# A change to a kernel

A Trainium2 kernel in raw Bass. Each change is traced through the code before it is run; then its result is given, and at the end why.

## The inputs

From the reference program:

~~~python
kernel_name = 'mk_conv_seq_d4_conv_nchw16_r2_0ba20d'
~~~

The reference program's inputs, by name, type and shape:

~~~text
x: float32 [1, 16, 64, 64]
L0_conv_style: float32 [1, 16, 64, 64]
L1_conv_pn_g: float32 [1024]
L1_conv_pn_b: float32 [1024]
L1_conv_Wqk_p: float32 [1024, 2048]
L1_conv_Wv_p: float32 [1024, 1024]
L1_conv_conv_p_w: float32 [128, 1, 3, 3]
L1_conv_conv_p_b: float32 [128]
L1_conv_Wout_p: float32 [1024, 1024]
L1_conv_pln_g: float32 [1024]
L1_conv_pln_b: float32 [1024]
L1_conv_Wqk_w: float32 [1024, 2048]
L1_conv_wn_g: float32 [16384]
L1_conv_wn_b: float32 [16384]
L1_conv_Wv_w: float32 [16384, 1024]
L1_conv_conv_w_w: float32 [128, 1, 3, 3]
L1_conv_conv_w_b: float32 [128]
L1_conv_Wout_w: float32 [1024, 16384]
L2_conv_w1: float32 [16, 16, 3, 3]
L2_conv_b1: float32 [16]
L2_conv_w2: float32 [16, 16, 3, 3]
L2_conv_b2: float32 [16]
L3_conv_pn_g: float32 [1024]
L3_conv_pn_b: float32 [1024]
L3_conv_Wqk_p: float32 [1024, 2048]
L3_conv_Wv_p: float32 [1024, 1024]
L3_conv_conv_p_w: float32 [128, 1, 3, 3]
L3_conv_conv_p_b: float32 [128]
L3_conv_Wout_p: float32 [1024, 1024]
L3_conv_pln_g: float32 [1024]
L3_conv_pln_b: float32 [1024]
L3_conv_Wqk_w: float32 [1024, 2048]
L3_conv_wn_g: float32 [16384]
L3_conv_wn_b: float32 [16384]
L3_conv_Wv_w: float32 [16384, 1024]
L3_conv_conv_w_w: float32 [128, 1, 3, 3]
L3_conv_conv_w_b: float32 [128]
L3_conv_Wout_w: float32 [1024, 16384]
~~~

## The kernel

This version passes the check below. Parts that the changes do not touch are left out, as marked.

~~~python
from contextlib import ExitStack
import numpy as np
import concourse.bass as bass
from concourse import mybir
F32 = mybir.dt.float32
ALU = mybir.AluOpType
ACT = mybir.ActivationFunctionType
AX = mybir.AxisListType
P = 128
C, IMG = 16, 64
HEADS = 8
XM = P // C
NX8 = IMG // XM
WIN = 32
NWIN = (IMG // WIN) ** 2
TOK = (IMG // XM) ** 2
PD = XM * XM * C
KT = PD // P
WD = WIN * WIN * C
SLOT = 2048
QUARTER = 4
HALF = 8
TURN = 2 * HALF
BANK = 512
EPS = 1e-5
SCALE = float(P) ** -0.5
OFF = -1e30
N_QKP, N_VP, N_QKW, N_OUTP = PD * 2 * PD // (P * SLOT), PD * PD // (P * SLOT), PD * 2 * PD // (P * SLOT), PD * PD // (P * SLOT)
N_VW, N_OUTW = WD * PD // (P * SLOT), PD * WD // (P * SLOT)
S_QKP = 0
S_VP = S_QKP + N_QKP
S_QKW = S_VP + N_VP
S_OUTP = S_QKW + N_QKW
S_VW = S_OUTP + N_OUTP
S_OUTW = S_VW + N_VW
PER_LAYER = S_OUTW + N_OUTW
TURNS = N_VW // TURN
GROUP = PD // P
N_QUARTERS = S_VW // QUARTER
N_HALVES = (N_VW + N_OUTW) // HALF
assert TURNS * TURN == N_VW == N_OUTW and HALF == GROUP and N_QUARTERS == TURN // QUARTER + 2
LAST_CUTS = (0, 4, 6, 7, 8)
CONST = {}
_at = 0
for _name, _n in (("ident", P), ("ones", P), ("blur_y", P), ("blur_x", 2 * IMG), ("pool", 32), ("mask_p", TOK),
                  ("mask_w", 32), ("spread", P), ("repeat", P), ("band", 3 * XM), ("edge", 2)):
    CONST[_name] = (_at, _n)
    _at += _n
N_CONST = _at
V_WNG, V_WNB, V_PNG, V_PNB, V_PLG, V_PLB, V_CPB, V_CWB, V_CPW, V_CWW = 0, 128, 256, 264, 272, 280, 288, 289, 290, 299
N_VEC = 308
N_SMALL = N_VEC - V_PNG
N_L2 = 2 * 9 * C + 2
def constants():
    c = np.zeros((P, N_CONST), np.float32)
    def put(name, a):
        c[:a.shape[0], CONST[name][0]:CONST[name][0] + a.shape[1]] = a
    p = np.arange(P)
    put("ident", np.eye(P))
    put("ones", np.ones((P, P)))
    g = np.exp(-0.5 * ((np.arange(13) - 6.0) / 2.0) ** 2)
    g /= g.sum()
    blur = np.zeros((IMG, IMG))
    for y in range(IMG):
        for k in range(13):
            s = abs(y + k - 6)
            blur[y, 2 * (IMG - 1) - s if s >= IMG else s] += g[k]
    put("blur_y", np.kron(np.eye(2), blur.T))
    halves = blur.T.reshape(IMG, NX8, 2, 4).transpose(2, 0, 1, 3).reshape(2, IMG, 32)
    put("blur_x", np.concatenate([np.kron(np.eye(2), h) for h in halves], 1))
    put("pool", np.equal.outer(p // 64 * C + p % C, np.arange(32)) / 16.0)
    t = np.arange(TOK)
    win, place = t // 32 * 2 + t // 4 % 2, t // 8 % 4 * 4 + t % 4
    put("mask_p", np.where(np.equal.outer(np.tile(win, 2), win), 0.0, OFF))
    q = np.arange(32)
    put("mask_w", np.where(np.equal.outer(q // 4, q // 4), 0.0, OFF))
    put("spread", np.tile(np.equal.outer(q, place // 2 * 4 + win), (1, 2)))
    put("repeat", np.equal.outer(np.arange(C), p % C))
    put("band", np.concatenate([np.equal.outer(p // C + 1 - dx, np.arange(XM)) for dx in range(3)], 1))
    put("edge", np.stack([p // C == XM - 1, p // C == 0], 1))
    return c
def build(nc, images, const, window_gains, small, l2w, quarters, halves, out, windows_last):
    with ExitStack() as ctx:
        def sb(name, *shape):
            return ctx.enter_context(nc.sbuf_tensor(name, list(shape), F32))
        def sem(name):
            return ctx.enter_context(nc.semaphore(name))
        ring = sb("ring", P, TURN * SLOT)
        extra = sb("extra", P, QUARTER * SLOT)
        cst = sb("cst", P, N_CONST)
        vec = sb("vec", P, 2, N_VEC)
        image = sb("image", P, IMG + 2, NX8 + 2)
        hidden = sb("hidden", P, IMG + 2, NX8 + 2)
        area = [sb(f"area{i}", P, 512) for i in range(10)]
        l2 = sb("l2", C, N_L2)
# ... lines 96 to 101 left out
        py = sb("py", P, 16, NX8)
# ... lines 103 to 106 left out
        v_pad = sb("v_pad", P, 163, 5)
        conv_p = sb("conv_p", P, 160, 5)
        wv_pad = sb("wv_pad", P, 27, 3)
        conv_w = sb("conv_w", P, 24, 3)
        soft = sb("soft", P, 3, 4)
        wqk_t = sb("wqk_t", P, 2, 32)
# ... lines 113 to 119 left out
        wf_t = sb("wf_t", P, HEADS, 32)
        zeros = sb("zeros", P, P)
        warm = sb("warm", P, 2)
        bank = [ctx.enter_context(nc.psum_tensor(f"bank{i}", [P, BANK], F32)) for i in range(8)]
        def cc(name, rows=P):
            a, n = CONST[name]
            return cst[0:rows, a:a + n]
        ident, ones = cc("ident"), cc("ones")
        pixels = image[:, 1:IMG + 1, 1:NX8 + 1]
        residual = area[9][:, :].rearrange("p (s j w) -> p s j w", s=4, w=32)
        def a3(i, n):
            return area[i][:, :].rearrange("p (a b) -> p a b", b=n)
        images_landed, const_landed, l2_landed = (sem(n) for n in ("images_landed", "const_landed", "l2_landed"))
        gains_landed, small_landed = sem("gains_landed"), sem("small_landed")
        quarter_landed = [sem(f"quarter_landed{j}") for j in range(N_QUARTERS)]
        half_landed = [sem(f"half_landed{b}") for b in range(2)]
        slots_used = sem("slots_used")
        last_landed = [sem(f"last_landed{n}") for n in range(len(LAST_CUTS) - 1)]
        last_stored = sem("last_stored")
        pads_zeroed = sem("pads_zeroed")
        dve_step = sem("dve_step")
        (squared, blurred_y, blurred_y2, blur_copied, blur2_copied, field_ready, mean_sq, l0_var, l0_std, l0_done,
         vec_turned, vec_copied, l2_repeated, l2_rep_copied, taps_built, image_turned) = (sem(n) for n in (
             "squared", "blurred_y", "blurred_y2", "blur_copied", "blur2_copied", "field_ready", "mean_sq",
# ... lines 144 to 161 left out
        staged, group_copied, group_turned, group_added = (sem(n) for n in (
            "staged", "group_copied", "group_turned", "group_added"))
# ... lines 164 to 167 left out
        l0_part = front[:, C * IMG:2 * C * IMG].rearrange("p (s n) -> p s n", s=2)
        l0_blur = front[:, 2 * C * IMG:2 * C * IMG + 4 * BANK].rearrange("p (s n) -> p s n", s=2)
        out_rows = extra[0:IMG, 0:2 * BANK]
        def quarter_of(j):
            at = None if j in (0, N_QUARTERS - 1) else (j - 1) * QUARTER * SLOT
            return extra[:, :] if at is None else ring[:, at:at + QUARTER * SLOT]
        def slot_of(s):
            if s < S_VW:
                return quarter_of(s // QUARTER)[:, s % QUARTER * SLOT:(s % QUARTER + 1) * SLOT]
            at = (s - S_VW) % TURN * SLOT
            return ring[:, at:at + SLOT]
        def used(L, s):
            return L * PER_LAYER + s
        def added(L, g=0):
            return L * (2 + 2 * TURNS) + 2 + g
        LAST = WIN - 4
        block = ctx.enter_context(nc.Block())
        @block.sync
        def _(sp):
            sp.dma_start(l0_in[:, :, :], images).then_inc(images_landed, 16)
            sp.dma_start(cst[:, :], const).then_inc(const_landed, 16)
            def load_quarter(L, j):
                sp.dma_start(quarter_of(j), quarters[L * N_QUARTERS + j]).then_inc(quarter_landed[j], 16)
            def load_half(L, t, b, lo=0, hi=HALF):
                sp.dma_start(ring[:, (b * HALF + lo) * SLOT:(b * HALF + hi) * SLOT],
                             halves[t * 2 + (L * N_HALVES + b)][:, lo * SLOT:hi * SLOT]).then_inc(half_landed[b], 16)
            for L in range(2):
                load_quarter(L, 0)
                for j in range(1, N_QUARTERS - 1):
                    if L:
                        sp.wait_ge(slots_used, used(L, -HALF if j < 3 else 0))
                    elif j == N_QUARTERS - 2:
                        sp.wait_ge(image_turned, 1)
                    load_quarter(L, j)
                sp.wait_ge(slots_used, used(L, QUARTER))
                load_quarter(L, N_QUARTERS - 1)
                sp.wait_ge(slots_used, used(L, 2 * QUARTER))
                load_half(L, 0, 0, 0, QUARTER)
                sp.wait_ge(slots_used, used(L, 3 * QUARTER))
                load_half(L, 0, 0, QUARTER, HALF)
                sp.wait_ge(slots_used, used(L, 5 * QUARTER))
                load_half(L, 0, 1)
                with sp.Fori(1, 2 * TURNS - L) as t:
                    for b in range(2):
                        sp.wait_ge(slots_used, t * TURN + (used(L, S_VW) + b * HALF - HALF))
                        load_half(L, t, b)
            t = 2 * TURNS - 1
            sp.wait_ge(slots_used, used(1, S_VW) + t * TURN - HALF)
            load_half(1, t, 0)
            for n, landed in enumerate(last_landed):
                lo, hi = LAST_CUTS[n], LAST_CUTS[n + 1]
                sp.wait_ge(slots_used, used(1, S_VW) + t * TURN - HALF + hi)
                sp.dma_start(ring[:, (HALF + lo) * SLOT:(HALF + hi) * SLOT],
                             halves[2 * N_HALVES - 1][:, lo * SLOT:hi * SLOT]).then_inc(landed, 16)
            sp.wait_ge(last_copied, 1)
            sp.dma_start(windows_last, area[5][:, :]).then_inc(last_stored, 16)
            sp.wait_ge(last_stored, 16)
            sp.wait_ge(rows_stored, 16 * 2)
        @block.tensor
        def _(pe):
            mm = nc.tensor.matmul
            def turn(dst, src, rows=P):
                return mm(dst, src, ident[0:rows, 0:rows], start=True, stop=True)
            def quarter_there(L, s):
                if s % QUARTER == 0:
                    pe.wait_ge(quarter_landed[s // QUARTER], 16 * (L + 1))
            def half_there(L, t, b):
                fills = (N_HALVES // 2 + 1, N_HALVES // 2)[b]
                pe.wait_ge(half_landed[b], t * 16 + 16 * (L * fills + (2, 1)[b]))
            pe.wait_ge(const_landed, 16)
            pe.wait_ge(images_landed, 16)
            for pair in range(8):
                m = mm(bank[pair // 4][:, pair % 4 * P:pair % 4 * P + P], l0_in[:, 2 * pair:2 * pair + 2, :].rearrange("p c x -> p (c x)"),
# ... lines 241 to 254 left out
                        m = mm(bank[dst][xh * 64:xh * 64 + 64, pair * 64:pair * 64 + 64],
                               l0_blur[:, sq, pair * P + img * 64:pair * P + img * 64 + 64], blur_x[:, xh, :], start=True, stop=True)
                m.then_inc(field_ready, 1)
            for xh in range(2):
                m = mm(bank[4][xh * 64:xh * 64 + 64, :], ident[0:IMG, 0:IMG],
                       l0_in[0:IMG].rearrange("p c (a h b) -> p c a h b", h=2, b=4)[:, :, :, xh, :], start=True, stop=True)
            m.then_inc(field_ready, 1)
            pe.wait_ge(gains_landed, 16)
            for i in range(4):
                turn(bank[2][:, i * P:(i + 1) * P], area[0][:, i * P:(i + 1) * P])
            pe.wait_ge(small_landed, 16)
            turn(bank[3][:, 0:2 * N_SMALL], area[1][0:2 * N_SMALL, 0:P], rows=2 * N_SMALL).then_inc(vec_turned, 1)
            pe.wait_ge(l0_done, 1)
            for x8 in range(NX8):
# ... lines 269 to 273 left out
            for L in range(2):
# ... lines 275 to 291 left out
                if L == 0:
                    pe.wait_ge(l2_landed, 16)
                    mm(bank[7][:, 0:N_L2], cc("repeat", C), l2[:, :], start=True, stop=True).then_inc(l2_repeated, 1)
                fl = a3(0, TOK)
                pe.wait_ge(fl_ready, L + 1)
                for s in range(S_QKP, S_VP):
                    quarter_there(L, s)
                    w = slot_of(s).rearrange("p (m h b d) -> p m b h d", m=2, b=2, d=P)
                    for m2 in range(2):
                        for b in range(2):
                            m = mm(bank[4 + m2][b * 64:b * 64 + 64, :], fl[:, s - S_QKP, :], w[:, m2, b], start=(s == S_QKP), stop=(s == S_VP - 1))
                    m.then_inc(slots_used, 1)
                for s in range(S_VP, S_QKW):
                    quarter_there(L, s)
                    w = slot_of(s).rearrange("p (t h b d) -> p t b h d", t=2, b=2, d=P)
                    for t in range(2):
                        kt = 2 * (s - S_VP) + t
                        for b in range(2):
                            m = mm(bank[6][b * 64:b * 64 + 64, :], fl[:, kt, :], w[:, t, b], start=(kt == 0), stop=(kt == KT - 1))
                    m.then_inc(slots_used, 1)
                def qk_of_windows(lo, hi):
                    for s in range(lo, hi):
                        quarter_there(L, s)
                        w = slot_of(s)
                        for j in range(4):
                            m = mm(bank[7][32 * j:32 * j + 32, :], pooled_n[:, s - S_QKW, :], w[:, j * BANK:(j + 1) * BANK],
                                   start=(s == S_QKW), stop=(s == S_OUTP - 1))
                        m.then_inc(slots_used, 1)
                    return m
                for n, (src, copied) in enumerate(((4, q_copied), (5, k_copied), (6, v_copied))):
# ... lines 322 to 349 left out
                m.then_inc(attn_ready, 1)
                pe.wait_ge(wqkt_copied, L + 1)
                mm(bank[3][0:32, 256:288], wqk_t[:, 0, :], wqk_t[:, 1, :], start=True, stop=True).then_inc(wscores_ready, 1)
                pe.wait_ge(pf_ready, L + 1)
                for s in range(S_OUTP, S_VW):
                    quarter_there(L, s)
                    w = slot_of(s).rearrange("p (t f n) -> p t f n", t=2, f=2)
                    for t in range(2):
                        h = 2 * (s - S_OUTP) + t
                        for f in range(2):
                            m = mm(bank[4][f * 64:f * 64 + 64, :], a3(8, TOK)[:, h, :], w[:, t, f], start=(h == 0), stop=(h == HEADS - 1))
                    m.then_inc(slots_used, 1)
                pe.wait_ge(nds_ready, L + 1)
                turn(bank[3][0:32, 288:320], ww[:, 2, :], rows=32)
                mm(bank[3][:, 320:321], cc("spread", 32), wstat[:, 4:5], start=True, stop=True).then_inc(nds_turned, 1)
                pe.wait_ge(outp_scaled, L + 1)
                for s8 in range(4):
                    m = turn(bank[5][:, s8 * P:s8 * P + P], area[5][:, s8 * P:s8 * P + P])
                m.then_inc(outp_turned, 1)
                mm(bank[0][:, :], zeros[:, :], area[9][:, :], start=True, stop=False)
                with pe.Fori(0, TURNS) as i:
                    for k in range(TURN):
                        if k % HALF == 0:
                            pe.wait_ge(staged, i * 2 + (2 * TURNS * L + k // 8 + 1))
                            half_there(L, i, k // HALF)
                        w = slot_of(S_VW + k).rearrange("p (j n) -> p j n", j=4)
                        for j in range(4):
                            at = k % 8 * 8 + j // 2 * 4
                            m = mm(bank[0][32 * j:32 * j + 4, :], stage[:, k // 8, at:at + 4], w[:, j], start=False, stop=False)
                        m.then_inc(slots_used, 1)
                mm(bank[0][:, :], zeros[:, :], area[9][:, :], start=False, stop=True).then_inc(wv_ready, 1)
                pe.wait_ge(wv_copied, L + 1)
                for hl in range(4):
                    m = turn(bank[1][:, hl * P:hl * P + P], area[4][:, hl * P:hl * P + P])
                m.then_inc(wv_turned, 1)
                pe.wait_ge(wvt_ready, L + 1)
                turn(bank[2][0:32, 0:P], wv_t[:, :]).then_inc(wvr_turned, 1)
                pe.wait_ge(wvr_copied, L + 1)
                mm(bank[2][:, P:P + 32], wv_rows[:, :], nds_t[:, :], start=True, stop=True).then_inc(wattn_ready, 1)
                pe.wait_ge(wf_ready, L + 1)
                def group(i, g, onto=None):
                    for h in range(GROUP):
                        if onto is None and h == 0:
                            half_there(L, i + TURNS, g)
                        elif onto is not None and h in LAST_CUTS:
                            pe.wait_ge(last_landed[LAST_CUTS.index(h)], 16)
                        w = slot_of(S_OUTW + g * GROUP + h).rearrange("p (j n) -> p j n", j=4)
                        for j in range(4):
                            m = mm(bank[6 + g][32 * j:32 * j + 32, :], wf_t[:, h, :], w[:, j],
                                   start=(h == 0 and onto is None), stop=(h == GROUP - 1))
                        m.then_inc(slots_used, 1)
                    return m
                def turn_group(copied, g):
                    pe.wait_ge(group_copied, copied)
                    for s8 in range(4):
                        m = turn(bank[4 + g][:, s8 * P:s8 * P + P], area[4 + g][:, s8 * P:s8 * P + P])
                    m.then_inc(group_turned, 1)
# ... lines 407 to 411 left out
                    def conv(n, src, dst):
                        def rows(dy, dx8):
                            return src[:, dy:dy + IMG, 1 + dx8:1 + dx8 + NX8]
                        mm(dst[:, :], taps[:, n, 0, :], rows(0, 0), start=True, stop=False)
                        for dy in range(3):
                            mm(dst[0:32, :], taps_edge[:, n, dy, 0, :], rows(dy, -1), start=False, stop=False)
                            mm(dst[96:128, :], taps_edge[:, n, dy, 1, :], rows(dy, 1), start=False, stop=False)
                        mm(dst[:, :], taps[:, n, 1, :], rows(1, 0), start=False, stop=False)
                        return mm(dst[:, :], taps[:, n, 2, :], rows(2, 0), start=False, stop=True)
# ... lines 421 to 437 left out
        @block.scalar
        def _(act):
            sc = nc.scalar
            act.dma_start(area[0][:, :], window_gains).then_inc(gains_landed, 16)
            act.dma_start(area[1][0:2 * N_SMALL, 0:P], small).then_inc(small_landed, 16)
            act.dma_start(l2[:, :], l2w).then_inc(l2_landed, 16)
            act.wait_ge(pads_zeroed, 1)
            sc.activation(warm[:, 0:1], zeros[:, 0:1], ACT.Sqrt)
            act.wait_ge(blurred_y, 1)
# ... lines 447 to 499 left out
                def copy_group(i, g):
                    act.wait_ge(slots_used, i * TURN + used(L, S_OUTW + GROUP * (g + 1)))
                    act.wait_ge(group_added, i * 2 + added(L, g - 1))
                    sc.copy(area[4 + g][:, :], bank[6 + g][:, :]).then_inc(group_copied, 1)
# ... lines 504 to 517 left out
        @block.gpsimd
        def _(pool):
            g = nc.gpsimd
            for buf in (image, hidden, v_pad, wv_pad, pooled_n, wf_t, taps_edge, zeros, area[9], conv_p, conv_w):
                shape = buf[tuple(slice(None) for _ in buf.shape)]
                m = g.memset(shape, 0.0)
            m.then_inc(pads_zeroed, 1)
            for L in range(2):
                vv = vec[:, L, :]
                pool.wait_ge(vec_copied, 1)
                pool.wait_ge(centered, 2 * L + 1)
                if L:
                    pool.wait_ge(wv_ready, L)
                g.tensor_tensor(a3(8, TOK), a3(0, TOK), vv[:, V_PNG:V_PNG + 8].unsqueeze(2).to_broadcast([P, 8, TOK]), ALU.mult).then_inc(gained, 1)
                pool.wait_ge(centered, 2 * L + 2)
                g.tensor_tensor(a3(7, NWIN), a3(2, NWIN), vv[:, V_WNG:V_WNG + P].unsqueeze(2).to_broadcast([P, P, NWIN]), ALU.mult).then_inc(gained_w, 1)
        @block.vector
        def _(dve):
            v = nc.vector
            steps = [0]
            def then(ins):
                steps[0] += 1
                ins.then_inc(dve_step, 1)
                dve.wait_ge(dve_step, steps[0])
# ... lines 542 to 563 left out
            v.tensor_tensor(l0_blur[:, 1, 0:BANK].rearrange("p (x8 xl c) -> p c x8 xl", xl=4, c=C),
                            work.rearrange("p (c x8 xl) -> p c x8 xl", c=C, xl=4),
                            bank[6][:, :].rearrange("p (c x8 xl) -> p c x8 xl", c=C, xl=4), ALU.add).then_inc(l0_done, 1)
            dve.wait_ge(image_turned, 1)
            dve.wait_ge(pads_zeroed, 1)
            v.tensor_copy(pixels, bank[4][:, :].rearrange("p (x y) -> p y x", x=NX8)).then_inc(image_ready, 1)
            def build_taps():
                dve.wait_ge(l2_rep_copied, 1)
                band = cc("band").rearrange("p (d x) -> p d x", d=3)
                for n in range(2):
                    w = l2_rep[:, n * 9 * C:(n + 1) * 9 * C].rearrange("p (y x c) -> p y x c", y=3, x=3)
                    for dx in range(3):
                        dst = taps[:, n] if dx == 0 else tap_tmp
                        for dy in range(3):
                            m = v.tensor_tensor(dst[:, dy, :].rearrange("p (x c) -> p x c", c=C), w[:, dy, dx, :].unsqueeze(1).to_broadcast([P, XM, C]),
                                                band[:, dx, :].unsqueeze(2).to_broadcast([P, XM, C]), ALU.mult)
                        then(m)
                        if dx:
                            then(v.tensor_tensor(taps[:, n], taps[:, n], tap_tmp[:, :, :], ALU.add))
                    for side, (dx, at) in enumerate(((0, 0), (2, C))):
                        m = v.tensor_scalar(taps_edge[:, n, :, side, at:at + C], w[:, :, dx, :], cc("edge")[:, side:side + 1], None, ALU.mult)
                then(m)
                v.tensor_copy(tap_tmp[:, 0, 0:1], taps[:, 0, 0, 0:1]).then_inc(taps_built, 1)
            def softmax(L, x, part, subtracted, exp_done, shape):
                def wide(i):
                    return part[i].unsqueeze(len(shape) - 1).to_broadcast(shape) if len(shape) == 3 else part[i].to_broadcast(shape)
                then(v.tensor_reduce(part[0], x, AX.X, ALU.max))
                v.tensor_tensor(x, x, wide(0), ALU.subtract).then_inc(subtracted, 1)
                dve.wait_ge(exp_done, L + 1)
                then(v.tensor_reduce(part[1], x, AX.X, ALU.add))
                then(v.reciprocal(part[2], part[1]))
                return v.tensor_tensor(x, x, wide(2), ALU.mult)
            for L in range(2):
# ... lines 597 to 653 left out
                for wx in range(2):
                    m = v.tensor_copy(vp[:, :, wx, 0:4, 0:4], vt[:, :, wx])
                then(m)
                dve.wait_ge(scores_ready, L + 1)
                s4 = area[4][:, 0:256].rearrange("p (h m) -> p h m", m=TOK)
                then(v.scalar_tensor_tensor(s4, bank[3][:, 0:256].rearrange("p (h m) -> p h m", m=TOK), SCALE,
                                            cc("mask_p").unsqueeze(1).to_broadcast([P, 4, TOK]), ALU.mult, ALU.add))
                softmax(L, s4, [soft[:, n, :] for n in range(3)], sub_ready, exp_ready, [P, 4, TOK]).then_inc(probs_ready, 1)
                flat = v_pad[:, :, :].rearrange("p a b -> p (a b)")
                taps9 = [4, 0, 1, 2, 3, 5, 6, 7, 8]
                for n, tap in enumerate(taps9):
                    at = (2 + tap // 3 - 1) * 5 + tap % 3 - 1
                    src = flat[:, at:at + 159 * 5].rearrange("p (a b) -> p a b", b=5)[:, :, 0:4]
                    wt = vv[:, V_CPW + tap:V_CPW + tap + 1]
                    if n == 0:
                        then(v.tensor_scalar(conv_p[:, 0:159, 0:4], src, wt, vv[:, V_CPB:V_CPB + 1], ALU.mult, ALU.add))
                    else:
                        then(v.scalar_tensor_tensor(conv_p[:, 0:159, 0:4], src, wt, conv_p[:, 0:159, 0:4], ALU.mult, ALU.add))
                cp = conv_p[:, :, :].rearrange("p (a w y) x -> p a w y x", w=2, y=5)
                ct = area[8][:, :].rearrange("p (a y w x) -> p a w y x", y=4, w=2, x=4)
                dve.wait_ge(scores_ready, L + 1)
# ... lines 675 to 679 left out
                for b in range(2):
                    m = v.tensor_tensor(both[:, b], both[:, b], bank[5 + b][:, 0:256].rearrange("p (h t) -> p h t", t=TOK), ALU.add)
                m.then_inc(pf_ready, 1)
                dve.wait_ge(wqk_turned, L + 1)
                for n in range(2):
                    m = v.tensor_copy(wqk_t[:, n, :].rearrange("p (j h w) -> p j h w", j=2, w=4),
                                      bank[7][:, :].rearrange("p (h j w) -> p j h w", j=4, w=32)[:, 2 * n:2 * n + 2, :, 0:4])
                m.then_inc(wqkt_copied, 1)
                dve.wait_ge(wscores_ready, L + 1)
                then(v.scalar_tensor_tensor(ww[:, 0, :], bank[3][0:32, 256:288], SCALE, cc("mask_w", 32), ALU.mult, ALU.add))
                then(softmax(L, ww[:, 0, :], [wstat[:, n:n + 1] for n in range(3)], wsub_ready, wexp_ready, [32, 32]))
# ... lines 691 to 702 left out
                v.tensor_copy(nds_t[:, :], bank[3][0:32, 288:320]).then_inc(nds_copied, 1)
                dve.wait_ge(slots_used, used(L, S_VW))
                v.tensor_scalar(area[5][:, :], bank[4][:, :], diag_tok[:, 0:1], None, ALU.mult).then_inc(outp_scaled, 1)
                dve.wait_ge(outp_turned, L + 1)
                part = bank[5][:, :].rearrange("p (s f y w n) -> p f w y n s", s=4, f=2, y=8, w=2)
                rows = pixels.rearrange("p (y n f) (w s) -> p f w y n s", n=4, f=2, s=4)
                for f in range(2):
                    for wx in range(2):
                        m = v.tensor_tensor(rows[:, f, wx], part[:, f, wx], rows[:, f, wx], ALU.add)
                    m.then_inc(group_added, 1)
                dve.wait_ge(wv_turned, L + 1)
                halves = bank[1][:, :].rearrange("p (h j w) -> p j h w", j=4, w=32)
                wvt = wv_t[:, :].rearrange("p (j h w) -> p j h w", j=2, w=4)
# ... lines 716 to 730 left out
                dve.wait_ge(wattn_ready, L + 1)
                v.tensor_tensor(wf_t[:, :, 0:4].rearrange("p h (y x) -> p h y x", x=2), bank[2][:, P:P + 32].rearrange("p (h y x) -> p h y x", y=2, x=2),
                                conv_w[:, :, :].rearrange("p (h y) x -> p h y x", y=3)[:, :, 0:2, 0:2], ALU.add).then_inc(wf_ready, 1)
                def add_group(i, g):
                    dve.wait_ge(group_turned, i * 2 + (2 * TURNS * L + g + 1))
                    grp = bank[4 + g][:, :].rearrange("p (s j w) -> p w j s", s=4, w=32)
                    for wy in range(2):
                        y = 1 + wy * WIN + 4 * g
                        rows = bass.ds(i * 8 + y, 4) if not isinstance(i, int) else slice(i * 8 + y, i * 8 + y + 4)
                        dst = image[:, rows, 1:1 + NX8].rearrange("p j (x s) -> p x j s", s=4)
                        m = v.tensor_tensor(dst, grp[:, 2 * wy:2 * wy + 2], dst, ALU.add)
                    m.then_inc(group_added, 1)
# ... lines 743 to 760 left out
def in_tiles(w, tiles):
    return w.reshape(-1, tiles, P, w.shape[1]).transpose(0, 2, 1, 3).reshape(-1, P, tiles * w.shape[1])
def kernel(**inputs):
    import concourse.bacc as bacc
    from concourse.bass_utils import run_bass_kernel_spmd
    def arr(name):
        return np.ascontiguousarray(inputs[name])
    nc = bacc.Bacc("TRN2", target_bir_lowering=False, num_devices=1, dynamic_dma_scratch_size=256)
    arrays = {}
    def dram(name, a):
        arrays[name] = np.ascontiguousarray(a)
        return nc.dram_tensor(name, a.shape, mybir.dt.from_np(a.dtype), kind="ExternalInput").ap()
    gains, smalls, first, rest = [], [], [], []
    for n in ("L1_conv", "L3_conv"):
        v = {k: arr(f"{n}_{k}") for k in ("pn_g", "pn_b", "pln_g", "pln_b", "conv_p_b", "conv_w_b", "conv_p_w", "conv_w_w", "wn_g", "wn_b")}
        gains += [v[k].reshape(P, P) for k in ("wn_g", "wn_b")]
        smalls += [v[k].reshape(-1, P) for k in ("pn_g", "pn_b", "pln_g", "pln_b", "conv_p_b", "conv_w_b")]
        smalls += [v[k].reshape(P, 9).T for k in ("conv_p_w", "conv_w_w")]
        first += [in_tiles(arr(f"{n}_{k}"), QUARTER * SLOT // arr(f"{n}_{k}").shape[1]) for k in ("Wqk_p", "Wv_p", "Wqk_w", "Wout_p")]
        rest += [in_tiles(arr(f"{n}_Wv_w"), HALF * SLOT // PD)]
        out_w = arr(f"{n}_Wout_w")
        rest += [in_tiles(out_w[:, at:at + SLOT], HALF) for at in range(0, WD, SLOT)]
    quarters, halves = dram("quarters", np.concatenate(first)), dram("halves", np.concatenate(rest))
    l2w = np.concatenate([arr(f"L2_conv_{k}").transpose(1, 2, 3, 0).reshape(C, 9 * C) for k in ("w1", "w2")]
                         + [arr(f"L2_conv_{k}").reshape(C, 1) for k in ("b1", "b2")], 1)
    images = dram("images", np.concatenate([arr("x")[0], arr("L0_conv_style")[0]], 1).transpose(1, 0, 2))
    const, l2 = dram("const", constants()), dram("l2w", l2w)
    window_gains, small = dram("window_gains", np.concatenate(gains, 1)), dram("small", np.concatenate(smalls))
    out = nc.dram_tensor("out", (2, WIN - 4, IMG * C), F32, kind="ExternalOutput").ap()
    windows_last = nc.dram_tensor("windows_last", (P, WIN * C), F32, kind="ExternalOutput").ap()
    build(nc, images, const, window_gains, small, l2, quarters, halves, out, windows_last)
    r = run_bass_kernel_spmd(nc, [arrays], core_ids=[0]).results[0]
    last = r["windows_last"].reshape(4, 32, WIN * C)[:, 0:NWIN].reshape(4, 2, 2, WIN, C).transpose(1, 0, 2, 3, 4).reshape(2, 4, IMG, C)
    rows = np.concatenate([r["out"].reshape(2, WIN - 4, IMG, C), last], 1)
    return np.ascontiguousarray(rows.reshape(IMG, IMG, C).transpose(2, 0, 1))[None]
~~~

## The check

Each version is built for the chip and then run in the instruction-level simulator with its race detector on. The run must end, and the outputs must be finite and agree with the reference within bounds. A version can fail by a data race, a semaphore race, a deadlock, NaN or inf, wrong values, a read of memory that it has not written, or a refusal by the build. The simulator fills memory that was never written with NaN and refuses most reads of bytes that still belong to an earlier tile.

## Change 1, to the kernel above

~~~diff
--- before.py
+++ after.py
@@ -36,17 +36,18 @@
 PER_LAYER = S_OUTW + N_OUTW
 TURNS = N_VW // TURN
 GROUP = PD // P
-N_QUARTERS = S_VW // QUARTER
-N_HALVES = (N_VW + N_OUTW) // HALF
-assert TURNS * TURN == N_VW == N_OUTW and HALF == GROUP and N_QUARTERS == TURN // QUARTER + 2
+N_HALVES = (TURN + N_VW + N_OUTW) // HALF
+assert TURNS * TURN == N_VW == N_OUTW and HALF == GROUP and S_VW == TURN + 2 * QUARTER
 LAST_CUTS = (0, 4, 6, 7, 8)
 CONST = {}
 _at = 0
-for _name, _n in (("ident", P), ("ones", P), ("blur_y", P), ("blur_x", 2 * IMG), ("pool", 32), ("mask_p", TOK),
-                  ("mask_w", 32), ("spread", P), ("repeat", P), ("band", 3 * XM), ("edge", 2)):
+for _name, _n in (("blur_y", P), ("blur_x", 2 * IMG), ("pool", 32), ("mask_p", TOK), ("band", 3 * XM), ("edge", 2),
+                  ("mask_w", 32), ("spread", P), ("repeat", P)):
     CONST[_name] = (_at, _n)
     _at += _n
 N_CONST = _at
+C_WIDE, C_LOW = CONST["pool"][0], CONST["mask_w"][0]
+LOW = 32
 V_WNG, V_WNB, V_PNG, V_PNB, V_PLG, V_PLB, V_CPB, V_CWB, V_CPW, V_CWW = 0, 128, 256, 264, 272, 280, 288, 289, 290, 299
 N_VEC = 308
 N_SMALL = N_VEC - V_PNG
@@ -56,8 +57,6 @@
     def put(name, a):
         c[:a.shape[0], CONST[name][0]:CONST[name][0] + a.shape[1]] = a
     p = np.arange(P)
-    put("ident", np.eye(P))
-    put("ones", np.ones((P, P)))
     g = np.exp(-0.5 * ((np.arange(13) - 6.0) / 2.0) ** 2)
     g /= g.sum()
     blur = np.zeros((IMG, IMG))
@@ -79,7 +78,7 @@
     put("band", np.concatenate([np.equal.outer(p // C + 1 - dx, np.arange(XM)) for dx in range(3)], 1))
     put("edge", np.stack([p // C == XM - 1, p // C == 0], 1))
     return c
-def build(nc, images, const, window_gains, small, l2w, quarters, halves, out, windows_last):
+def build(nc, images, blurs, const, const_low, window_gains, small, l2w, ends, halves, out, windows_last):
     with ExitStack() as ctx:
         def sb(name, *shape):
             return ctx.enter_context(nc.sbuf_tensor(name, list(shape), F32))
@@ -120,23 +119,25 @@
         wf_t = sb("wf_t", P, HEADS, 32)
         zeros = sb("zeros", P, P)
         warm = sb("warm", P, 2)
+        ident = sb("ident", P, P)[:, :]
+        ones = sb("ones", P, P)[:, :]
         bank = [ctx.enter_context(nc.psum_tensor(f"bank{i}", [P, BANK], F32)) for i in range(8)]
         def cc(name, rows=P):
             a, n = CONST[name]
             return cst[0:rows, a:a + n]
-        ident, ones = cc("ident"), cc("ones")
         pixels = image[:, 1:IMG + 1, 1:NX8 + 1]
         residual = area[9][:, :].rearrange("p (s j w) -> p s j w", s=4, w=32)
         def a3(i, n):
             return area[i][:, :].rearrange("p (a b) -> p a b", b=n)
-        images_landed, const_landed, l2_landed = (sem(n) for n in ("images_landed", "const_landed", "l2_landed"))
+        images_landed, blurs_landed, const_landed, l2_landed = (sem(n) for n in ("images_landed", "blurs_landed", "const_landed", "l2_landed"))
         gains_landed, small_landed = sem("gains_landed"), sem("small_landed")
-        quarter_landed = [sem(f"quarter_landed{j}") for j in range(N_QUARTERS)]
+        extra_landed = sem("extra_landed")
         half_landed = [sem(f"half_landed{b}") for b in range(2)]
         slots_used = sem("slots_used")
         last_landed = [sem(f"last_landed{n}") for n in range(len(LAST_CUTS) - 1)]
         last_stored = sem("last_stored")
         pads_zeroed = sem("pads_zeroed")
+        ident_built = sem("ident_built")
         dve_step = sem("dve_step")
         (squared, blurred_y, blurred_y2, blur_copied, blur2_copied, field_ready, mean_sq, l0_var, l0_std, l0_done,
          vec_turned, vec_copied, l2_repeated, l2_rep_copied, taps_built, image_turned) = (sem(n) for n in (
@@ -168,13 +169,10 @@
         l0_part = front[:, C * IMG:2 * C * IMG].rearrange("p (s n) -> p s n", s=2)
         l0_blur = front[:, 2 * C * IMG:2 * C * IMG + 4 * BANK].rearrange("p (s n) -> p s n", s=2)
         out_rows = extra[0:IMG, 0:2 * BANK]
-        def quarter_of(j):
-            at = None if j in (0, N_QUARTERS - 1) else (j - 1) * QUARTER * SLOT
-            return extra[:, :] if at is None else ring[:, at:at + QUARTER * SLOT]
         def slot_of(s):
-            if s < S_VW:
-                return quarter_of(s // QUARTER)[:, s % QUARTER * SLOT:(s % QUARTER + 1) * SLOT]
-            at = (s - S_VW) % TURN * SLOT
+            if s < QUARTER or S_VW - QUARTER <= s < S_VW:
+                return extra[:, s % QUARTER * SLOT:(s % QUARTER + 1) * SLOT]
+            at = (s - (QUARTER if s < S_VW else S_VW)) % TURN * SLOT
             return ring[:, at:at + SLOT]
         def used(L, s):
             return L * PER_LAYER + s
@@ -185,22 +183,32 @@
         @block.sync
         def _(sp):
             sp.dma_start(l0_in[:, :, :], images).then_inc(images_landed, 16)
-            sp.dma_start(cst[:, :], const).then_inc(const_landed, 16)
-            def load_quarter(L, j):
-                sp.dma_start(quarter_of(j), quarters[L * N_QUARTERS + j]).then_inc(quarter_landed[j], 16)
+            sp.dma_start(cst[:, 0:C_WIDE], blurs).then_inc(blurs_landed, 16)
+            def load_end(L, n):
+                sp.dma_start(extra[:, :], ends[2 * L + n]).then_inc(extra_landed, 16)
+            def load_small():
+                sp.dma_start(area[0][:, :], window_gains).then_inc(gains_landed, 16)
+                sp.dma_start(area[1][0:2 * N_SMALL, 0:P], small).then_inc(small_landed, 16)
+                sp.dma_start(cst[:, C_WIDE:C_LOW], const).then_inc(const_landed, 16)
+                sp.dma_start(cst[0:LOW, C_LOW:], const_low).then_inc(const_landed, 16)
+                sp.dma_start(l2[:, :], l2w).then_inc(l2_landed, 16)
             def load_half(L, t, b, lo=0, hi=HALF):
                 sp.dma_start(ring[:, (b * HALF + lo) * SLOT:(b * HALF + hi) * SLOT],
-                             halves[t * 2 + (L * N_HALVES + b)][:, lo * SLOT:hi * SLOT]).then_inc(half_landed[b], 16)
+                             halves[t * 2 + (L * N_HALVES + 2 + b)][:, lo * SLOT:hi * SLOT]).then_inc(half_landed[b], 16)
             for L in range(2):
-                load_quarter(L, 0)
-                for j in range(1, N_QUARTERS - 1):
-                    if L:
-                        sp.wait_ge(slots_used, used(L, -HALF if j < 3 else 0))
-                    elif j == N_QUARTERS - 2:
-                        sp.wait_ge(image_turned, 1)
-                    load_quarter(L, j)
+                load_end(L, 0)
+                if L == 0:
+                    load_small()
+                if L:
+                    sp.wait_ge(slots_used, used(L, -HALF))
+                load_half(L, -1, 0)
+                if L:
+                    sp.wait_ge(slots_used, used(L, 0))
+                else:
+                    sp.wait_ge(image_turned, 1)
+                load_half(L, -1, 1)
                 sp.wait_ge(slots_used, used(L, QUARTER))
-                load_quarter(L, N_QUARTERS - 1)
+                load_end(L, 1)
                 sp.wait_ge(slots_used, used(L, 2 * QUARTER))
                 load_half(L, 0, 0, 0, QUARTER)
                 sp.wait_ge(slots_used, used(L, 3 * QUARTER))
@@ -228,13 +236,16 @@
             mm = nc.tensor.matmul
             def turn(dst, src, rows=P):
                 return mm(dst, src, ident[0:rows, 0:rows], start=True, stop=True)
-            def quarter_there(L, s):
-                if s % QUARTER == 0:
-                    pe.wait_ge(quarter_landed[s // QUARTER], 16 * (L + 1))
             def half_there(L, t, b):
                 fills = (N_HALVES // 2 + 1, N_HALVES // 2)[b]
-                pe.wait_ge(half_landed[b], t * 16 + 16 * (L * fills + (2, 1)[b]))
-            pe.wait_ge(const_landed, 16)
+                before = 1 if t is None else (3, 2)[b]
+                pe.wait_ge(half_landed[b], (0 if t is None else t) * 16 + 16 * (L * fills + before))
+            def first_there(L, s):
+                if s in (0, S_VW - QUARTER):
+                    pe.wait_ge(extra_landed, 16 * (2 * L + (2 if s else 1)))
+                elif s in (QUARTER, QUARTER + HALF):
+                    half_there(L, None, s // HALF)
+            pe.wait_ge(blurs_landed, 16)
             pe.wait_ge(images_landed, 16)
             for pair in range(8):
                 m = mm(bank[pair // 4][:, pair % 4 * P:pair % 4 * P + P], l0_in[:, 2 * pair:2 * pair + 2, :].rearrange("p c x -> p (c x)"),
@@ -255,10 +266,12 @@
                         m = mm(bank[dst][xh * 64:xh * 64 + 64, pair * 64:pair * 64 + 64],
                                l0_blur[:, sq, pair * P + img * 64:pair * P + img * 64 + 64], blur_x[:, xh, :], start=True, stop=True)
                 m.then_inc(field_ready, 1)
+            pe.wait_ge(ident_built, 2)
             for xh in range(2):
                 m = mm(bank[4][xh * 64:xh * 64 + 64, :], ident[0:IMG, 0:IMG],
                        l0_in[0:IMG].rearrange("p c (a h b) -> p c a h b", h=2, b=4)[:, :, :, xh, :], start=True, stop=True)
             m.then_inc(field_ready, 1)
+            pe.wait_ge(const_landed, 16 * 2)
             pe.wait_ge(gains_landed, 16)
             for i in range(4):
                 turn(bank[2][:, i * P:(i + 1) * P], area[0][:, i * P:(i + 1) * P])
@@ -295,14 +308,14 @@
                 fl = a3(0, TOK)
                 pe.wait_ge(fl_ready, L + 1)
                 for s in range(S_QKP, S_VP):
-                    quarter_there(L, s)
+                    first_there(L, s)
                     w = slot_of(s).rearrange("p (m h b d) -> p m b h d", m=2, b=2, d=P)
                     for m2 in range(2):
                         for b in range(2):
                             m = mm(bank[4 + m2][b * 64:b * 64 + 64, :], fl[:, s - S_QKP, :], w[:, m2, b], start=(s == S_QKP), stop=(s == S_VP - 1))
                     m.then_inc(slots_used, 1)
                 for s in range(S_VP, S_QKW):
-                    quarter_there(L, s)
+                    first_there(L, s)
                     w = slot_of(s).rearrange("p (t h b d) -> p t b h d", t=2, b=2, d=P)
                     for t in range(2):
                         kt = 2 * (s - S_VP) + t
@@ -311,7 +324,7 @@
                     m.then_inc(slots_used, 1)
                 def qk_of_windows(lo, hi):
                     for s in range(lo, hi):
-                        quarter_there(L, s)
+                        first_there(L, s)
                         w = slot_of(s)
                         for j in range(4):
                             m = mm(bank[7][32 * j:32 * j + 32, :], pooled_n[:, s - S_QKW, :], w[:, j * BANK:(j + 1) * BANK],
@@ -352,7 +365,7 @@
                 mm(bank[3][0:32, 256:288], wqk_t[:, 0, :], wqk_t[:, 1, :], start=True, stop=True).then_inc(wscores_ready, 1)
                 pe.wait_ge(pf_ready, L + 1)
                 for s in range(S_OUTP, S_VW):
-                    quarter_there(L, s)
+                    first_there(L, s)
                     w = slot_of(s).rearrange("p (t f n) -> p t f n", t=2, f=2)
                     for t in range(2):
                         h = 2 * (s - S_OUTP) + t
@@ -362,10 +375,6 @@
                 pe.wait_ge(nds_ready, L + 1)
                 turn(bank[3][0:32, 288:320], ww[:, 2, :], rows=32)
                 mm(bank[3][:, 320:321], cc("spread", 32), wstat[:, 4:5], start=True, stop=True).then_inc(nds_turned, 1)
-                pe.wait_ge(outp_scaled, L + 1)
-                for s8 in range(4):
-                    m = turn(bank[5][:, s8 * P:s8 * P + P], area[5][:, s8 * P:s8 * P + P])
-                m.then_inc(outp_turned, 1)
                 mm(bank[0][:, :], zeros[:, :], area[9][:, :], start=True, stop=False)
                 with pe.Fori(0, TURNS) as i:
                     for k in range(TURN):
@@ -378,6 +387,10 @@
                             m = mm(bank[0][32 * j:32 * j + 4, :], stage[:, k // 8, at:at + 4], w[:, j], start=False, stop=False)
                         m.then_inc(slots_used, 1)
                 mm(bank[0][:, :], zeros[:, :], area[9][:, :], start=False, stop=True).then_inc(wv_ready, 1)
+                pe.wait_ge(outp_scaled, L + 1)
+                for s8 in range(4):
+                    m = turn(bank[5][:, s8 * P:s8 * P + P], area[5][:, s8 * P:s8 * P + P])
+                m.then_inc(outp_turned, 1)
                 pe.wait_ge(wv_copied, L + 1)
                 for hl in range(4):
                     m = turn(bank[1][:, hl * P:hl * P + P], area[4][:, hl * P:hl * P + P])
@@ -438,9 +451,6 @@
         @block.scalar
         def _(act):
             sc = nc.scalar
-            act.dma_start(area[0][:, :], window_gains).then_inc(gains_landed, 16)
-            act.dma_start(area[1][0:2 * N_SMALL, 0:P], small).then_inc(small_landed, 16)
-            act.dma_start(l2[:, :], l2w).then_inc(l2_landed, 16)
             act.wait_ge(pads_zeroed, 1)
             sc.activation(warm[:, 0:1], zeros[:, 0:1], ACT.Sqrt)
             act.wait_ge(blurred_y, 1)
@@ -518,6 +528,9 @@
         @block.gpsimd
         def _(pool):
             g = nc.gpsimd
+            g.memset(ones, 1.0).then_inc(ident_built, 1)
+            pool.wait_ge(ident_built, 1)
+            g.affine_select(ident, ones, [[1, P]], ALU.is_equal, 0.0, base=0, channel_multiplier=-1).then_inc(ident_built, 1)
             for buf in (image, hidden, v_pad, wv_pad, pooled_n, wf_t, taps_edge, zeros, area[9], conv_p, conv_w):
                 shape = buf[tuple(slice(None) for _ in buf.shape)]
                 m = g.memset(shape, 0.0)
@@ -569,6 +582,7 @@
             v.tensor_copy(pixels, bank[4][:, :].rearrange("p (x y) -> p y x", x=NX8)).then_inc(image_ready, 1)
             def build_taps():
                 dve.wait_ge(l2_rep_copied, 1)
+                dve.wait_ge(const_landed, 16 * 2)
                 band = cc("band").rearrange("p (d x) -> p d x", d=3)
                 for n in range(2):
                     w = l2_rep[:, n * 9 * C:(n + 1) * 9 * C].rearrange("p (y x c) -> p y x c", y=3, x=3)
@@ -584,11 +598,13 @@
                         m = v.tensor_scalar(taps_edge[:, n, :, side, at:at + C], w[:, :, dx, :], cc("edge")[:, side:side + 1], None, ALU.mult)
                 then(m)
                 v.tensor_copy(tap_tmp[:, 0, 0:1], taps[:, 0, 0, 0:1]).then_inc(taps_built, 1)
-            def softmax(L, x, part, subtracted, exp_done, shape):
+            def softmax(L, x, part, subtracted, exp_done, shape, meanwhile=None):
                 def wide(i):
                     return part[i].unsqueeze(len(shape) - 1).to_broadcast(shape) if len(shape) == 3 else part[i].to_broadcast(shape)
                 then(v.tensor_reduce(part[0], x, AX.X, ALU.max))
                 v.tensor_tensor(x, x, wide(0), ALU.subtract).then_inc(subtracted, 1)
+                if meanwhile:
+                    meanwhile()
                 dve.wait_ge(exp_done, L + 1)
                 then(v.tensor_reduce(part[1], x, AX.X, ALU.add))
                 then(v.reciprocal(part[2], part[1]))
@@ -654,21 +670,30 @@
                 for wx in range(2):
                     m = v.tensor_copy(vp[:, :, wx, 0:4, 0:4], vt[:, :, wx])
                 then(m)
+                flat = v_pad[:, :, :].rearrange("p a b -> p (a b)")
+                taps9 = [4, 0, 1, 2, 3, 5, 6, 7, 8]
+                def conv_taps(lo, hi):
+                    for n in range(lo, hi):
+                        tap = taps9[n]
+                        at = (2 + tap // 3 - 1) * 5 + tap % 3 - 1
+                        src = flat[:, at:at + 159 * 5].rearrange("p (a b) -> p a b", b=5)[:, :, 0:4]
+                        wt = vv[:, V_CPW + tap:V_CPW + tap + 1]
+                        if n == 0:
+                            then(v.tensor_scalar(conv_p[:, 0:159, 0:4], src, wt, vv[:, V_CPB:V_CPB + 1], ALU.mult, ALU.add))
+                        else:
+                            then(v.scalar_tensor_tensor(conv_p[:, 0:159, 0:4], src, wt, conv_p[:, 0:159, 0:4], ALU.mult, ALU.add))
+                conv_taps(0, 3)
                 dve.wait_ge(scores_ready, L + 1)
                 s4 = area[4][:, 0:256].rearrange("p (h m) -> p h m", m=TOK)
                 then(v.scalar_tensor_tensor(s4, bank[3][:, 0:256].rearrange("p (h m) -> p h m", m=TOK), SCALE,
                                             cc("mask_p").unsqueeze(1).to_broadcast([P, 4, TOK]), ALU.mult, ALU.add))
-                softmax(L, s4, [soft[:, n, :] for n in range(3)], sub_ready, exp_ready, [P, 4, TOK]).then_inc(probs_ready, 1)
-                flat = v_pad[:, :, :].rearrange("p a b -> p (a b)")
-                taps9 = [4, 0, 1, 2, 3, 5, 6, 7, 8]
-                for n, tap in enumerate(taps9):
-                    at = (2 + tap // 3 - 1) * 5 + tap % 3 - 1
-                    src = flat[:, at:at + 159 * 5].rearrange("p (a b) -> p a b", b=5)[:, :, 0:4]
-                    wt = vv[:, V_CPW + tap:V_CPW + tap + 1]
-                    if n == 0:
-                        then(v.tensor_scalar(conv_p[:, 0:159, 0:4], src, wt, vv[:, V_CPB:V_CPB + 1], ALU.mult, ALU.add))
-                    else:
-                        then(v.scalar_tensor_tensor(conv_p[:, 0:159, 0:4], src, wt, conv_p[:, 0:159, 0:4], ALU.mult, ALU.add))
+                softmax(L, s4, [soft[:, n, :] for n in range(3)], sub_ready, exp_ready, [P, 4, TOK], lambda: conv_taps(3, 4)).then_inc(probs_ready, 1)
+                conv_taps(4, 9)
+                dve.wait_ge(wqk_turned, L + 1)
+                for n in range(2):
+                    m = v.tensor_copy(wqk_t[:, n, :].rearrange("p (j h w) -> p j h w", j=2, w=4),
+                                      bank[7][:, :].rearrange("p (h j w) -> p j h w", j=4, w=32)[:, 2 * n:2 * n + 2, :, 0:4])
+                m.then_inc(wqkt_copied, 1)
                 cp = conv_p[:, :, :].rearrange("p (a w y) x -> p a w y x", w=2, y=5)
                 ct = area[8][:, :].rearrange("p (a y w x) -> p a w y x", y=4, w=2, x=4)
                 dve.wait_ge(scores_ready, L + 1)
@@ -680,11 +705,6 @@
                 for b in range(2):
                     m = v.tensor_tensor(both[:, b], both[:, b], bank[5 + b][:, 0:256].rearrange("p (h t) -> p h t", t=TOK), ALU.add)
                 m.then_inc(pf_ready, 1)
-                dve.wait_ge(wqk_turned, L + 1)
-                for n in range(2):
-                    m = v.tensor_copy(wqk_t[:, n, :].rearrange("p (j h w) -> p j h w", j=2, w=4),
-                                      bank[7][:, :].rearrange("p (h j w) -> p j h w", j=4, w=32)[:, 2 * n:2 * n + 2, :, 0:4])
-                m.then_inc(wqkt_copied, 1)
                 dve.wait_ge(wscores_ready, L + 1)
                 then(v.scalar_tensor_tensor(ww[:, 0, :], bank[3][0:32, 256:288], SCALE, cc("mask_w", 32), ALU.mult, ALU.add))
                 then(softmax(L, ww[:, 0, :], [wstat[:, n:n + 1] for n in range(3)], wsub_ready, wexp_ready, [32, 32]))
@@ -703,13 +723,6 @@
                 v.tensor_copy(nds_t[:, :], bank[3][0:32, 288:320]).then_inc(nds_copied, 1)
                 dve.wait_ge(slots_used, used(L, S_VW))
                 v.tensor_scalar(area[5][:, :], bank[4][:, :], diag_tok[:, 0:1], None, ALU.mult).then_inc(outp_scaled, 1)
-                dve.wait_ge(outp_turned, L + 1)
-                part = bank[5][:, :].rearrange("p (s f y w n) -> p f w y n s", s=4, f=2, y=8, w=2)
-                rows = pixels.rearrange("p (y n f) (w s) -> p f w y n s", n=4, f=2, s=4)
-                for f in range(2):
-                    for wx in range(2):
-                        m = v.tensor_tensor(rows[:, f, wx], part[:, f, wx], rows[:, f, wx], ALU.add)
-                    m.then_inc(group_added, 1)
                 dve.wait_ge(wv_turned, L + 1)
                 halves = bank[1][:, :].rearrange("p (h j w) -> p j h w", j=4, w=32)
                 wvt = wv_t[:, :].rearrange("p (j h w) -> p j h w", j=2, w=4)
@@ -731,6 +744,14 @@
                 dve.wait_ge(wattn_ready, L + 1)
                 v.tensor_tensor(wf_t[:, :, 0:4].rearrange("p h (y x) -> p h y x", x=2), bank[2][:, P:P + 32].rearrange("p (h y x) -> p h y x", y=2, x=2),
                                 conv_w[:, :, :].rearrange("p (h y) x -> p h y x", y=3)[:, :, 0:2, 0:2], ALU.add).then_inc(wf_ready, 1)
+                dve.wait_ge(outp_turned, L + 1)
+                part = bank[5][:, :].rearrange("p (s f y w n) -> p f w y n s", s=4, f=2, y=8, w=2)
+                rows = pixels.rearrange("p (y n f) (w s) -> p f w y n s", n=4, f=2, s=4)
+                for f in range(2):
+                    for wx in range(2):
+                        m = v.tensor_tensor(rows[:, f, wx], part[:, f, wx], rows[:, f, wx], ALU.add)
+                    m.then_inc(group_added, 1)
+                dve.wait_ge(group_added, added(L))
                 def add_group(i, g):
                     dve.wait_ge(group_turned, i * 2 + (2 * TURNS * L + g + 1))
                     grp = bank[4 + g][:, :].rearrange("p (s j w) -> p w j s", s=4, w=32)
@@ -776,19 +797,23 @@
         gains += [v[k].reshape(P, P) for k in ("wn_g", "wn_b")]
         smalls += [v[k].reshape(-1, P) for k in ("pn_g", "pn_b", "pln_g", "pln_b", "conv_p_b", "conv_w_b")]
         smalls += [v[k].reshape(P, 9).T for k in ("conv_p_w", "conv_w_w")]
-        first += [in_tiles(arr(f"{n}_{k}"), QUARTER * SLOT // arr(f"{n}_{k}").shape[1]) for k in ("Wqk_p", "Wv_p", "Wqk_w", "Wout_p")]
+        slots = np.concatenate([in_tiles(arr(f"{n}_{k}"), SLOT // arr(f"{n}_{k}").shape[1]) for k in ("Wqk_p", "Wv_p", "Wqk_w", "Wout_p")])
+        first += [slots[a:a + QUARTER].transpose(1, 0, 2).reshape(1, P, -1) for a in (0, S_VW - QUARTER)]
+        rest += [slots[a:a + HALF].transpose(1, 0, 2).reshape(1, P, -1) for a in (QUARTER, QUARTER + HALF)]
         rest += [in_tiles(arr(f"{n}_Wv_w"), HALF * SLOT // PD)]
         out_w = arr(f"{n}_Wout_w")
         rest += [in_tiles(out_w[:, at:at + SLOT], HALF) for at in range(0, WD, SLOT)]
-    quarters, halves = dram("quarters", np.concatenate(first)), dram("halves", np.concatenate(rest))
+    ends, halves = dram("ends", np.concatenate(first)), dram("halves", np.concatenate(rest))
     l2w = np.concatenate([arr(f"L2_conv_{k}").transpose(1, 2, 3, 0).reshape(C, 9 * C) for k in ("w1", "w2")]
                          + [arr(f"L2_conv_{k}").reshape(C, 1) for k in ("b1", "b2")], 1)
     images = dram("images", np.concatenate([arr("x")[0], arr("L0_conv_style")[0]], 1).transpose(1, 0, 2))
-    const, l2 = dram("const", constants()), dram("l2w", l2w)
+    table = constants()
+    blurs, const, const_low = dram("blurs", table[:, :C_WIDE]), dram("const", table[:, C_WIDE:C_LOW]), dram("const_low", table[:LOW, C_LOW:])
+    l2 = dram("l2w", l2w)
     window_gains, small = dram("window_gains", np.concatenate(gains, 1)), dram("small", np.concatenate(smalls))
     out = nc.dram_tensor("out", (2, WIN - 4, IMG * C), F32, kind="ExternalOutput").ap()
     windows_last = nc.dram_tensor("windows_last", (P, WIN * C), F32, kind="ExternalOutput").ap()
-    build(nc, images, const, window_gains, small, l2, quarters, halves, out, windows_last)
+    build(nc, images, blurs, const, const_low, window_gains, small, l2, ends, halves, out, windows_last)
     r = run_bass_kernel_spmd(nc, [arrays], core_ids=[0]).results[0]
     last = r["windows_last"].reshape(4, 32, WIN * C)[:, 0:NWIN].reshape(4, 2, 2, WIN, C).transpose(1, 0, 2, 3, 4).reshape(2, 4, IMG, C)
     rows = np.concatenate([r["out"].reshape(2, WIN - 4, IMG, C), last], 1)
~~~

### Trace

1. Hunks in order.
 - Constants: `N_HALVES` now counts 16 first-phase slots. `ident` and `ones` leave the table. `C_WIDE` and `C_LOW` cut it.
 - Buffers: `ident` and `ones` become own SBUF tensors. Semaphores `blurs_landed`, `extra_landed` and `ident_built` appear; `quarter_landed` goes.
 - `slot_of` is rewritten.
 - SP: `load_end`, `load_small`, `load_half(L, -1, b)`.
 - PE: `first_there`, new waits on blurs, ident and const; the turn of `area[5]` into bank 5 moves after the Wv loop.
 - ACT: three DMAs move to SP.
 - Pool: `memset` and `affine_select` build the identity.
 - DVE: a const wait in `build_taps`, `meanwhile` in `softmax`, split `conv_taps`, earlier copy to `wqk_t`, later add from bank 5 with a new `group_added` wait.
 - Host: `ends`, `halves` and a table in three parts.

2. Numbers. `PD` = 8·8·16 = 1024, so the first four counts are 8, 4, 8, 4. `S_VP`=8, `S_QKW`=12, `S_OUTP`=20, `S_VW`=24. `N_VW`=`N_OUTW`=64, `TURNS`=4, `PER_LAYER`=152. `S_VW == TURN + 2 * QUARTER` is 24 = 16+8. `N_HALVES` = 144/8 = 18.

3. Do slots and data agree? `slot_of`: s=0..3 and 20..23 use `extra` columns s%4; s=4 maps to ring 0, s=11 to 7, s=12 to 8, s=19 to 15. The host makes `slots` of shape (24, P, 2048): one 2048-wide row tile or two 1024-wide tiles each, the grouping that each matmul view takes. `ends` takes 0..3 and 20..23; `rest` takes 4..11 and 12..19, then 8 Wv and 8 Wout halves, 18 per layer. `load_half(L, -1, b)` reads index 18L+b; t=0 reads 18L+2+b; the last piece reads 35. All match.

4. Can a wait on `half_landed` be met by the wrong fill? Half 0 per layer has 1 + 2 split + 7 = 10 fills, half 1 has 1+1+7 = 9, matching `fills`.
 - L=0: `first_there` at s=4 waits 16 on half 0, at s=12 waits 16 on half 1. The next half 0 increment is issued after `slots_used` ≥ 8, when PE has passed the s=4 wait. The next half 1 fill needs 20, past s=12.
 - t=0 waits 48 and 32, the full totals. Middle, t=1: the half 0 fill needs `slots_used` ≥ 32, past the t=0 wait. Last, t=7: 112+48 = 160.
 - L=1: half 0 waits 160+16, with its load issued after 144; PE took the 160 wait at 136.
 Layer 1's last half 1 uses `last_landed`. Every threshold is a full total, so no in-flight pair can stand in for another.

5. Are loaded bytes overwritten while read? Ring 0..3 holds s=4..7, reloaded at ≥8; ring 4..7 holds s=8..11, reloaded at ≥12; ring 8..15 holds s=12..19, reloaded at ≥20. `extra` is reloaded at ≥4, then in layer 1 long after 24. Layer 1's first ring half waits 144, the second 152. `extra_landed` waits are 16, 32, 48, 64; the second increment needs `slots_used` 4, after the first wait. Clean.

6. Does the first load hit the layer-0 scratch? `front` is defined in left-out lines. Formerly only ring slots 12..15 waited for `image_turned`; now 8..15 do, while 0..7 were already free of it. The protected range only grows.

7. Can SP block PE? SP's `image_turned` wait comes after `load_small`, which issues gains, small, both const pieces and l2. PE's waits of 32 and 16 before `image_turned` are therefore fed. No cycle.

8. Constants: who writes what is read? Blurs are columns 0..255, waited on by `blurs_landed`. `pool`, `mask_p`, `band` and `edge` have 128 rows. `mask_w` and `spread` need 32 rows and `repeat` 16, all inside `LOW`. PE waits for both const DMAs at 32, and DVE does so in `build_taps`; `mask_p` and `mask_w` are read after PE results. Unseen readers in left-out lines are not judged.

9. Identity. The `memset` of `ones` increments `ident_built` to 1, Pool waits 1, then `affine_select` evaluates j−p, keeps ones at equality and fills 0 elsewhere. The GPSIMD page of the Trainium skill says consecutive Pool instructions do not synchronise the cores; this wait settles that anyway. PE waits 2 before the first printed `ident` use. Earlier left-out PE lines could use `ones`, but none is shown. Both operands are SBUF, legal for Pool. The cst loses 256 columns and the two tensors add 256.

10. Does moving the bank 5 turn make a cycle? DVE issues `outp_scaled` after `slots_used` ≥ 24, then waits `wv_turned`. PE runs the Wv loop, `wv_ready`, waits `outp_scaled`, turns, `outp_turned`, waits `wv_copied`, turns, `wv_turned`. DVE reaches `wf_ready` before waiting on `outp_turned`, already given. No cycle.

11. Do `area[5]`, bank 5 or `image` meet a new neighbour? `copy_group(0,1)` writes `area[5]` after `group_added` ≥ 10L+2, given only after the bank 5 turn and both adds. `turn_group` on bank 5 needs that copy. DVE's left-out lines between run after `wv_turned`, hence after the turn read `area[5]`. Bank 5 reads overlap PE groups only in banks 6 and 7. `copy_group(0,0)` needs 10L+1 and touches `area[4]` and bank 6; `area[4]` was turned before `wv_turned`. `add_group` then reads `image` just written by the same engine: the added `dve.wait_ge(group_added, added(L))` equals 10L+2, the exact count (2+8 in layer 0). A VectorE read-after-write needs a wait that covers the write, or an explicit drain.

12. Convolution taps earlier. `conv_taps(0, 3)` follows `then(m)` on `v_pad`; each tap waits on its own `dve_step`, so 3, 1 and 5 taps chain through `conv_p`. During `meanwhile`, ACT works on `s4`, disjoint from `conv_p`. `vv` is older: Pool waits `vec_copied` before producing the normalised input from which v comes.

13. Earlier `wqk_turned` wait: can PE need `pf_ready` or `ct` first? The printed PE order has `attn_ready`, then `wqkt_copied`, then `pf_ready`. `wqk_turned` comes from left-out lines before `attn_ready`; `probs_ready` is already given by DVE. An unseen wait there on a later DVE step would hang, but no printed line shows one. `wqk_t` is overwritten in layer 1 long after layer 0's `wscores_ready`.

14. Weighing: no printed fault. The riskiest new access is the late read-modify-write of `pixels` followed by `add_group`, closed by the `group_added` wait at 10L+2; the reused `half_landed` counters close by the thresholds of step 4. Residual risk lies in left-out lines around `wqk_turned` and constant readers. The forecast is that it passes.

Verdict before the run: it passes the check (chance of passing: 86 in 100).

### Result

The version passed the check. It also gave the right result on a Trainium2 chip.

## Why change 1 passed

A near version failed with a data race:

~~~text
RaceCondition: Single-core race (core 0)
READ(image) without proper synchronization with prior op WRITE(image) which is DVE instruction #129, but this READ is only synchronized with DVE instructions through #128.
Prior Instruction I-1612 : DVE TensorTensor out=[dt.float32@image_set+21:[[660, 128], [20, 32], [1, 4]]] in=[dt.float32@bank5_set+64:[[512, 128], [8, 8], [1, 4], [128, 4]], dt.float32@image_set+21:[[660, 128], [20, 32], [1, 4]]] op=AluOpType.add 
[cut]
~~~

From that version to this one:

~~~diff
--- before.py
+++ after.py
@@ -752,4 +752,5 @@
                         m = v.tensor_tensor(rows[:, f, wx], part[:, f, wx], rows[:, f, wx], ALU.add)
                     m.then_inc(group_added, 1)
+                dve.wait_ge(group_added, added(L))
                 def add_group(i, g):
                     dve.wait_ge(group_turned, i * 2 + (2 * TURNS * L + g + 1))
~~~

The easiest break is the late residual add. After `wf_ready`, DVE adds bank 5 into `image` through `rows`; `add_group` then reads and writes `image` on the same engine. Without the new wait, the printed ordering runs DVE, ACT, PE, DVE: `copy_group(0, 0)` waits for `group_added` at `added(L, -1)` = 10L+1, the increment on the last f=0 add. PE turns that copy and raises `group_turned`. So the f=1 adds are uncovered.

The near version's message fits. Its prior write at `image_set+21` with input `bank5_set+64` is f=1, wx=0, called #129, while the read was synchronised only through #128, the f=0 add that increments. The reader is cut, so `add_group(i, 0)` is likely. `dve.wait_ge(group_added, added(L))` waits for 10L+2, reached only when both f passes are complete.

The deciding rule is the VectorE page's: the DRAIN does not make a same-engine read-after-write safe; a semaphore does. In the old kernel the adds stood before the `wv_turned` and `wattn_ready` waits. The chain PE needs through `wvt_ready` likely covered them; its DVE increment is in left-out lines. The near version on a chip: not run.

The trace in hindsight. The forecast was right. Step 11 decided it: it named `copy_group(0,0)` at 10L+1, `copy_group(0,1)` at 10L+2, and closed the DVE reread of `image` with the added wait at 10L+2. It did not spell out that 10L+1 alone would leave the f=1 adds open. Recounted and agreeing: 18 halves per layer, fills 10 and 9, waits 16, 48, 32, 160, reload points 8, 12, 20, 144 and 152, and 10 `group_added` increments in layer 0. Steps 6, 8, 9, 12 and 13 rested partly on left-out lines; the pass settles their doubts about `front`, other readers of the constants and `ones`, and the place of `wqk_turned`, for this version.

To carry over. When a VectorE read-modify-write is moved down next to another access of the same buffer, count which increment the remaining cross-engine chain really waits for; here it covered only the first of two passes, and one wait for the full count closed the gap.
